# A change to a kernel

A Trainium2 kernel in raw Bass. Each change is traced through the code before it is run; then its result is given, and at the end why.

## The inputs

From the reference program:

~~~python
kernel_name = 'mk_seq_postln_d1_jaxref_r8_513749'
_drawn_inputs = setup_inputs
def setup_inputs(seed: int=0):
    np.random.seed(seed)
    _w = jnp.asarray
    def _L0_attn_setup():
        import jax, jax.numpy as jnp
        import numpy as np
        import math
        FEATURE_DIM = 128
        NUM_HEADS = 16
        HEAD_SIZE = FEATURE_DIM // NUM_HEADS
        key = jax.random.key(seed)
        ks = jax.random.split(key, 5)
        B, T, C = (4, 256, FEATURE_DIM)
        scale = 1.0 / math.sqrt(C)
        x = jax.random.normal(ks[0], (B, T, C), dtype=jnp.float32)
        W_qkv = jax.random.uniform(ks[1], (3 * C, C), jnp.float32, -scale, scale)
        b_qkv = jax.random.uniform(ks[2], (3 * C,), jnp.float32, -scale, scale)
        W_out = jax.random.uniform(ks[3], (C, C), jnp.float32, -scale, scale)
        b_out = jax.random.uniform(ks[4], (C,), jnp.float32, -scale, scale)
        return {'x': x, 'W_qkv': W_qkv, 'b_qkv': b_qkv, 'W_out': W_out, 'b_out': b_out}
    _L0_attn_in = _L0_attn_setup()
    def _L0_ffn_setup():
        import jax, jax.numpy as jnp
        import numpy as np
        NUM_EXPERTS = 8
        TOP_K = 2
        ROUTE_SCALE = 1.0
        DIM = 128
        HID = 128
        B, S = (2, 512)
        key = jax.random.key(seed)
        ks = jax.random.split(key, 9)
        sc = 0.05
        return {'x': jax.random.normal(ks[0], (B, S, DIM), dtype=jnp.float32), 'gate_w': jax.random.normal(ks[1], (NUM_EXPERTS, DIM), dtype=jnp.float32) * sc, 'w1': jax.random.normal(ks[2], (NUM_EXPERTS, HID, DIM), dtype=jnp.float32) * sc, 'w2': jax.random.normal(ks[3], (NUM_EXPERTS, DIM, HID), dtype=jnp.float32) * sc, 'w3': jax.random.normal(ks[4], (NUM_EXPERTS, HID, DIM), dtype=jnp.float32) * sc, 'sw1': jax.random.normal(ks[5], (HID, DIM), dtype=jnp.float32) * sc, 'sw2': jax.random.normal(ks[6], (DIM, HID), dtype=jnp.float32) * sc, 'sw3': jax.random.normal(ks[7], (HID, DIM), dtype=jnp.float32) * sc, 'expert_bias': jnp.zeros((NUM_EXPERTS,), dtype=jnp.float32)}
    _L0_ffn_in = _L0_ffn_setup()
    _d = {'L0_attn_x': _L0_attn_in['x'], 'L0_attn_W_qkv': _L0_attn_in['W_qkv'], 'L0_attn_b_qkv': _L0_attn_in['b_qkv'], 'L0_attn_W_out': _L0_attn_in['W_out'], 'L0_attn_b_out': _L0_attn_in['b_out'], 'L0_ffn_gate_w': _L0_ffn_in['gate_w'], 'L0_ffn_w1': _L0_ffn_in['w1'], 'L0_ffn_w2': _L0_ffn_in['w2'], 'L0_ffn_w3': _L0_ffn_in['w3'], 'L0_ffn_sw1': _L0_ffn_in['sw1'], 'L0_ffn_sw2': _L0_ffn_in['sw2'], 'L0_ffn_sw3': _L0_ffn_in['sw3'], 'L0_ffn_expert_bias': _L0_ffn_in['expert_bias']}
    _x0 = _d['L0_attn_x']
    _d['L0_attn_x'] = jax.random.normal(jax.random.fold_in(jax.random.key(seed), 1), (32, 256, 128), dtype=_x0.dtype)
    del _x0
    return _d
def setup_inputs(seed=0):
    import zlib
    import numpy as np
    out = dict(_drawn_inputs(seed))
    spreads = {'L0_ffn_expert_bias': (0.0, 0.31)}
    factors = {'L0_ffn_gate_w': 2.791}
    for name, (base, spread) in spreads.items():
        noise = np.random.default_rng([zlib.crc32(name.encode()), seed]).standard_normal(out[name].shape)
        drawn = base * np.exp(spread * noise) if base else spread * noise
        out[name] = jnp.asarray(drawn.astype(out[name].dtype))
    for name, factor in factors.items():
        out[name] = (out[name] * factor).astype(out[name].dtype)
    return out
~~~

## The kernel

This version passes the check below. Parts that the changes do not touch are left out, as marked.

~~~python
from contextlib import ExitStack
import numpy as np
import concourse.bass as bass
from concourse import mybir
ALU = mybir.AluOpType
ACT = mybir.ActivationFunctionType
AX_X = mybir.AxisListType.X
F32 = mybir.dt.float32
BF16 = mybir.dt.bfloat16
F32R = mybir.dt.float32r
P = 128
RING = 4
# ... lines 13 to 16 left out
HALF = 64
# ... lines 18 to 32 left out
def attention_moe_layer(nc, x, xT, wqT, wkT, wvT, bq, bk, bv, woT, bo, gateT, ebias, rank, w1T, w3T, w2T, out):
    C, N = xT.shape
    B = 32
    T = N // B
    NT = T // P
    D = 8
    H = C // D
    E = gateT.shape[1]
    NE = E + 1
    TILES = N // P
    SCALE = float(D) ** -0.5
    EPS = 1e-5
    G = 512
    GT = G // P
    GROUPS = N // G
    NC = len(QPART)
    ROWS = NC * D
    PAIRS = H // 2
    assert C == P and H == 16 and NT == 2 and ROWS + 2 <= HALF
    with ExitStack() as ctx:
        def sb(name, shape, dt=F32):
            return ctx.enter_context(nc.sbuf_tensor(name, shape, dt))
        def sem(name):
            return ctx.enter_context(nc.semaphore(name))
# ... lines 57 to 68 left out
        w2_sb = sb("w2_sb", [P, NE, P])
        ident, ident_bf = sb("ident", [P, P]), sb("ident_bf", [P, P], BF16)
        used_first = sb("used_first", [P, P])
        minus_half, ones = sb("minus_half", [P, GT]), sb("ones", [P, NT, 2, PAIRS])
        x1T = sb("x1T", [P, N])
        logits = sb("logits", [P, TILES, E])
# ... lines 75 to 94 left out
        banks = [ctx.enter_context(nc.psum_tensor(f"bank{n}", [P, 512], F32)) for n in range(8)]
# ... lines 96 to 123 left out
        gate_mm, logits_set = sem("gate_mm"), sem("logits_set")
# ... lines 125 to 127 left out
        MAX_BANK, MAX_BACK = three_banks(3)
        EXP_BANK, EXP_BACK = three_banks(9)
# ... lines 130 to 146 left out
        CHUNK = P // E
        CHUNKS = TILES // CHUNK
        EARLY = (CHUNKS - 1) * CHUNK
# ... lines 150 to 152 left out
        def slots(engine, body):
            for s in range(-4, B):
                body(Slot(0, s))
        TAILS = [Slot(0, B + n) for n in range(3)]
        DEPTH = 3
        LAG, HID_LAG = 4, 1
        places = [stack[:].rearrange("p h t -> p (h t)").bitcast(F32)[:, n * G:(n + 1) * G]
                  for stack in q_stack[:2] + k_stack[:2] + q_stack[2:] + k_stack[2:] for n in range(PAIRS * T // 2 // G)]
        places += [sb(f"place{n}", [P, G])[:] for n in range(8)]
        def take(count):
            return [places.pop(0) for _ in range(count)]
        scores, biased, equal, weights, first_sel = (v.rearrange("p (a e) -> p a e", e=E) for v in take(5))
        gated, act, hid, hid_s = (take(DEPTH) for _ in range(4))
        weight_b, weight2_b = ([v[:].rearrange("p j t -> p (j t)") for v in probs[n:n + E]] for n in (0, E))
        weightsT, y_sb, res2 = take(3)
        weightsT, y_sb, res2 = (v.rearrange("p (a c) -> p a c", c=P) for v in (weightsT, y_sb, res2))
        x1_sb = [v.rearrange("p (a c) -> p a c", c=P) for v in take(2)]
        x_hi, x_lo = ([sb(f"x_{part}{r}", [P, G], F32R) for r in range(2)] for part in ("hi", "lo"))
        w_stage = [x1T[:, N - (m + 1) * NE * P:N - m * NE * P].rearrange("p (n c) -> p n c", n=NE) for m in range(2)]
        best = sb("best", [P, TILES])
        stats2, mv2 = sb("stats2", [P, GT, 6]), sb("mv2", [P, GT, 2])
        var_eps2, rstd2 = sb("var_eps2", [P, GT]), sb("rstd2", [P, GT])
        up1_ps, up3_ps, down_ps = banks[0:3], banks[3:6], banks[6:8]
        exp_logits, route_step, weights_T, weightsT_set = (sem(n) for n in ("exp_logits", "route_step", "weights_T", "weightsT_set"))
        route_out = [sem(f"route_out{n}") for n in range(2)]
        weight_in, x1_in = [sem(f"weight_in{e}") for e in range(E)], [sem(f"x1_in{r}") for r in range(2)]
        w_hi_set, w_lo_set, x_hi_set, x_lo_set = (sem(n) for n in ("w_hi_set", "w_lo_set", "x_hi_set", "x_lo_set"))
        gated_set, up_mm, act_set, hid_set, square_set, hids_set, down_mm = (
            sem(n) for n in ("gated_set", "up_mm", "act_set", "hid_set", "square_set", "hids_set", "down_mm"))
# ... lines 182 to 198 stand in the diff
            return g * NE + (n + 1)
        def routed(g, n):
            return g * E + (n if n >= 0 else n + 1)
        def past(g, n):
            return not isinstance(g, int) or g >= n
        block = ctx.enter_context(nc.Block())
        @block.sync
        def _(sp):
            sp.dma_start(wq_sb[:], wqT).then_inc(w_in, 16)
            def load(b):
                sp.dma_start(xT_sb[b.ring][:], xT[:, bass.ds(b.n * T, T)]).then_inc(xT_in[b.ring], 16)
            def route_to_dram(chunks, n):
                sp.wait_ge(weightsT_set, n)
                sp.dma_start(route_dram.rearrange("(c r) e t -> (r e) c t", r=CHUNK)[:, chunks], weightsT[:, chunks]).then_inc(route_out[n - 1], 16)
            def load_weight(g, e):
                sp.dma_start(weight_b[e].rearrange("p (a t) -> p a t", t=P),
                             route_dram[bass.ds(g * GT, GT), e:e + 1, :].rearrange("a e t -> e a t").to_broadcast([P, GT, P])
                             ).then_inc(weight_in[e], 16)
            def keep_rows(b):
                sp.wait_ge(x1_set, b.count(2, 2))
                sp.dma_start(x1_dram[bass.ds(b.n * NT, NT), :, :].rearrange("i p c -> p i c"), x1_new[:]).then_inc(x1_kept, 16)
            load(Batch(0, 0, B))
            for dst, src in ((wk_sb, wkT), (bq_sb, bq), (bk_sb, bk)):
                sp.dma_start(dst[:], src).then_inc(w_in, 16)
            sp.dma_start(wv_sb[:], wvT).then_inc(wv_in, 16)
            def slot(t):
                b = t.stack
                if b.live and b.later(RING):
                    sp.wait_ge(score_mm, b.count(H, H * (1 - RING)))
                elif b.live:
                    sp.wait_ge(k_ones, 2 * (b.c + 1))
                b = t.load
                if b.live:
                    if b.later(RING) and not t.stack.later(RING):
                        sp.wait_ge(v_mm, b.count(1, 1 - RING))
# ... lines 234 to 258 left out
                if b.live:
                    sp.wait_ge(split_step, steps(b, 4))
# ... lines 261 to 265 left out
                    sp.wait_ge(split_step, steps(b, 8))
                    if b.c == 0:
                        sp.wait_ge(q_split_set, 4)
                    for part in range(PARTS):
                        first, count = QPART.index(part), QPART.count(part)
                        sp.dma_start(q_parts_dram[b.ring, :, :, first:first + count].rearrange("h d c t -> (h d) c t"),
                                     q_parts[b.ring % 2][:, part:part + 1, :].to_broadcast([P, count, T])).then_inc(parts_out, 16)
            slots(sp, slot)
            def write_out(g):
                sp.wait_ge(y_set, g * GT)
                sp.dma_start(out[bass.ds(g * GT - GT, GT), :, :].rearrange("i p c -> p i c"), y_sb[:]).then_inc(y_out, 16)
            sp.wait_ge(route_out[0], 16)
            def group(g, r):
                if isinstance(g, int) and g == 2:
                    sp.wait_ge(x1_kept, 16 * B)
                for e in range(E):
                    if past(g, 1):
                        sp.wait_ge(gated_set, g * E + (e - E + 1))
                        sp.wait_ge(square_set, g * E + (e - E + 1))
                    else:
                        sp.wait_ge(av_mm, 4 * (B - 1) + e // 4 + 1)
                    load_weight(g, e)
                    if e == E - 1:
                        if past(g, 2):
                            sp.wait_ge(res2_set, g - 1)
                        sp.dma_start(x1_sb[r][:], x1_dram[bass.ds(g * GT, GT), :, :].rearrange("i p c -> p i c")).then_inc(x1_in[r], 16)
                    if e == E - 1 and isinstance(g, int) and g == 0:
                        keep_rows(TAILS[0].norm)
                    if e == 5 and isinstance(g, int) and g == 1:
# ... lines 295 to 308 stand in the diff
            pool.wait_ge(consts_set, 1)
            pool.affine_select(out=ident[:], in_=ident[:], compare_op=ALU.not_equal, fill=1.0, base=0,
                               pattern=[[-1, P]], channel_multiplier=1).then_inc(consts_set, 1)
            pool.memset(minus_half[:], -0.5).then_inc(consts_set, 1)
            pool.memset(ones[:], 1.0).then_inc(consts_set, 1)
            pool.wait_ge(consts_set, 4)
            pool.tensor_copy(ident_bf[:], ident[:]).then_inc(consts_set, 1)
            columns = ident[:].rearrange("p (g w) -> p g w", w=32)
            pool.tensor_copy(used_first[:, 0:4 * W].rearrange("p (g w) -> p g w", w=W), columns[:, :, 0:W]).then_inc(consts_set, 1)
            pool.tensor_copy(used_first[:, 4 * W:P].rearrange("p (g w) -> p g w", g=4), columns[:, :, W:32]).then_inc(consts_set, 1)
            def split_x(g, r):
                pool.wait_ge(x_hi_set, g + 1)
                pool.tensor_tensor(x_lo[r][:], x1T[:, bass.ds(g * G, G)], x_hi[r][:], ALU.subtract).then_inc(x_lo_set, 1)
            def slot(t):
                rows_and_parts(t)
                keep_transposed(t)
                if t.soft.c == B - 2:
                    split_x(0, 0)
            def keep_transposed(t):
                b = t.norm
# ... lines 329 to 331 left out
            def rows_and_parts(t):
                b = t.neg
                if b.live:
# ... lines 335 to 339 left out
                    pool.tensor_tensor(two[:, :, :, 0, :], negated, ones[:], ALU.mult).then_inc(max_hi_set, 1)
                    pool.wait_ge(max_hi_set, b.count(1, 1))
                    pool.tensor_tensor(two[:, :, :, 1, :], negated, two[:, :, :, 0, :], ALU.subtract).then_inc(max_lo_set, 1)
# ... lines 343 to 359 left out
                if p.live:
                    pool.tensor_copy(k_split[:, 0, :], kf[:]).then_inc(split_step, 1)
                    pool.wait_ge(split_step, steps(p, 1))
                    pool.tensor_tensor(rk[:], kf[:], k_split[:, 0, :], ALU.subtract).then_inc(split_step, 1)
                b = t.norm
                if b.live:
                    pool.wait_ge(eps_set, b.count(1, 1))
                    pool.tensor_tensor(rstd[:], var_eps[:], minus_half[:, 0:NT], ALU.pow).then_inc(rstd_set, 1)
# ... lines 368 to 371 left out
                if p.live:
                    pool.tensor_tensor(k_split[:, 1, :], kf[:], k_split[:, 0, :], ALU.subtract).then_inc(split_step, 1)
                if b.live:
                    for i in range(NT):
                        pool.tensor_scalar(x1_new[:, i, :], res[:, i, :], mv[:, i, 0:1], rstd[:, i:i + 1],
                                           ALU.subtract, ALU.mult).then_inc(x1_set, 1)
                if p.live:
# ... lines 379 to 381 left out
                    pool.tensor_tensor(k_split[:, 2, :], rk[:], k_split[:, 1, :], ALU.subtract).then_inc(split_step, 1)
                if p.live and p.c:
                    pool.tensor_copy(q_split[:, 0, :], qf[:]).then_inc(split_step, 1)
                    pool.wait_ge(split_step, steps(p, 5))
                    pool.tensor_tensor(rq[:], qf[:], q_split[:, 0, :], ALU.subtract).then_inc(split_step, 1)
                    pool.tensor_tensor(q_split[:, 1, :], qf[:], q_split[:, 0, :], ALU.subtract).then_inc(split_step, 1)
                    pool.wait_ge(split_step, steps(p, 7))
                    pool.tensor_tensor(q_split[:, 2, :], rq[:], q_split[:, 1, :], ALU.subtract).then_inc(split_step, 1)
                for m in range(2):
                    for n in range(0, NE, 3):
                        if t.soft.c == split_slot(m, n):
                            pool.wait_ge(w_hi_set, m * (NE // 3) + n // 3 + 1)
                            pool.tensor_tensor(w_lo[m][:, n:n + 3, :], w_stage[m][:, n:n + 3, :], w_hi[m][:, n:n + 3, :],
                                               ALU.subtract).then_inc(w_lo_set, 1)
# ... lines 396 to 403 stand in the diff
                        pool.wait_ge(square_set, g * E + n)
                        pool.tensor_tensor(hid_s[n % DEPTH], hid[n % DEPTH], weight2_b[n - 1],
                                           ALU.mult).then_inc(hids_set, 1)
                    if n == LO_AT and (not isinstance(g, int) or g < GROUPS - 1):
                        split_x(g + 1, 1 - r)
                    if isinstance(g, int) and (g, n) == (0, 2):
                        rows_and_parts(TAILS[1])
                    if isinstance(g, int) and (g, n) == (0, 3):
# ... lines 412 to 423 stand in the diff
                if not isinstance(g, int) or g:
                    act_e.wait_ge(up_mm, (g - 1) * (2 * NE))
                nc.scalar.activation(x_hi[r][:], x1T[:, bass.ds(g * G, G)], ACT.Copy).then_inc(x_hi_set, 1)
            def load_constants():
                for dst, src in ((wo_sb, woT), (bo_sb, bo.to_broadcast([P, C])),
                                 (gate_sb, gateT), (ebias_sb, ebias.to_broadcast([P, E])), (rank_sb, rank.to_broadcast([P, E]))):
                    act_e.dma_start(dst[:], src).then_inc(c_in, 16)
                for half in range(2):
                    act_e.dma_start(bv_dram[HALF * half:HALF * half + HALF].rearrange("(g u d) o -> g u (d o)", g=4, u=2),
                                    bv[0, 0:1, HALF * half:HALF * half + HALF].rearrange("o (u g d) -> (o g) u d", u=2, g=4)).then_inc(bv_out, 16)
            def load_expert(m):
                dst, src = ((w_stage[0], w1T), (w_stage[1], w3T), (w2_sb, w2T))[m]
                act_e.dma_start(dst[:], src).then_inc(expert_in[m], 16)
            def slot(t, first=0, last=H):
                for h in range(first, last):
                    if (t.soft.c, h) == (B - 2, ACT_SPLIT):
# ... lines 440 to 442 left out
                    if b.live:
# ... lines 444 to 446 left out
                        nc.scalar.activation(probs[h][:], score_ps[EXP_BANK[h]][:].rearrange("p (j t) -> p j t", j=NT), ACT.Exp).then_inc(exp_done, 1)
                    if not b.looped and b.c == B - 3 and h == ACT_ROUTE:
                        act_e.wait_ge(logits_set, EARLY // NT)
                        nc.scalar.activation(scores[:, 0:EARLY, :], logits[:, 0:EARLY, :], ACT.Exp, scale=-1.0).then_inc(exp_logits, 1)
# ... lines 451 to 488 left out
                    if b.live and h == ACT_K:
                        if b.c == 0 and not b.looped:
                            act_e.wait_ge(w_in, 16 * 4)
                            nc.scalar.activation(bqs[:], bq_sb[:], ACT.Copy, scale=SCALE).then_inc(bqs_set, 1)
                            act_e.wait_ge(bqs_set, 1)
                        act_e.wait_ge(k_mm, b.count(1, 1))
                        if t.norm.live:
                            act_e.wait_ge(res_set, t.norm.count(1, 1))
# ... lines 497 to 499 left out
                    if b.live and h == ACT_Q:
# ... lines 501 to 505 left out
                        nc.scalar.activation(qf[:], q_place(b), ACT.Identity, bias=bqs[:, 0:1], scale=SCALE).then_inc(qk_f, 1)
                    if b.live and h == 12:
                        for m in range(2):
                            for n in range(0, NE, 3):
# ... lines 510 to 518 left out
                    act_e.wait_ge(bv_out, 16 * 2)
                    act_e.dma_start(bv_sb[:], bv_dram).then_inc(bv_in, 16)
            slots(act_e, slot)
            slot(TAILS[0], 0, 8)
            def square(g, e):
                act_e.wait_ge(weight_in[e], g * 16 + 16)
                if past(g, 1):
                    act_e.wait_ge(hids_set, g * E + (e - E + 1))
                nc.scalar.activation(weight2_b[e], weight_b[e], ACT.Square).then_inc(square_set, 1)
            def group(g, r):
# ... lines 529 to 537 stand in the diff
                        act_e.wait_ge(up_mm, g * (2 * NE) + 1)
                    if past(g, 1) or n >= DEPTH:
                        act_e.wait_ge(hid_set, done(g, n - DEPTH))
# ... lines 541 to 546 stand in the diff
                        slot(TAILS[0], 8, H)
# ... lines 548 to 553 stand in the diff
                if j == 0 and h == 0:
                    pe.wait_ge(max_in[b.ring], b.lap(32, 32))
                if j == 0 and (b.later(1) or h >= EXP_BACK[h]):
                    pe.wait_ge(exp_done, b.count(H, h + 1 - EXP_BACK[h]))
                first, last = HALF * (h % 2), HALF * (h % 2) + ROWS + 2
                mm = pe.matmul(score_ps[EXP_BANK[h]][:, j * T:(j + 1) * T], k_stack[b.ring][first:last, h // 2, j * P:(j + 1) * P],
                               q_stack[b.ring][first:last, h // 2, :], start=True, stop=True)
                if j == NT - 1:
                    mm.then_inc(score_mm, 1)
            def row_maxima_scores(b, h, i):
# ... lines 564 to 568 left out
                first, last = HALF * other, HALF * other + ROWS
                mm = pe.matmul(max_ps[MAX_BANK[h]][:, i * T:(i + 1) * T], q_stack[b.ring][first:last, h // 2, i * P:(i + 1) * P],
                               k_stack[b.ring][first:last, h // 2, :], start=True, stop=True)
                if i == NT - 1:
                    mm.then_inc(max_mm, 1)
            def values(b, quad, j):
                half, u = quad // 2, quad % 2
# ... lines 576 to 581 left out
                for hh in range(4):
                    mm = pe.matmul(av_ps[32 * hh:32 * hh + 32, half * T:(half + 1) * T], v_aug[b.ring][:, 2 * j + half, u, hh, :],
                                   probs[4 * quad + hh][:, j, :], start=(u == 0 and j == 0), stop=(u == 1 and j == 1))
                if j == 1:
                    mm.then_inc(av_mm, 1)
# ... lines 587 to 597 left out
            def routing_by_tile(ps, first, last, n):
                pe.wait_ge(route_step, n * ROUTE_STEPS)
                for c in range(first, last):
                    mm = pe.transpose(ps[:, c * P:(c + 1) * P], weights[:, CHUNK * c:CHUNK * (c + 1), :].rearrange("p a e -> p (a e)"), ident[:])
                mm.then_inc(weights_T, 1)
            def slot(t, first=0, last=PAIRS):
                for p in range(first, last):
# ... lines 605 to 625 left out
                    if b.live and p == PE_YK:
                        if b.c == 0:
                            pe.wait_ge(c_in, 16 * 5)
                        for i in range(NT):
                            mm = pe.matmul(left[:, i * P:(i + 1) * P], attc[:, i * P:(i + 1) * P], wo_sb[:], start=True, stop=True)
# ... lines 631 to 643 left out
                    if b.live and p == PE_VQ:
# ... lines 645 to 647 left out
                        for i in range(NT):
                            mm = pe.matmul(left[:, i * P:(i + 1) * P], xT_sb[b.ring][:, i * P:(i + 1) * P], wv_sb[:], start=True, stop=True)
# ... lines 650 to 661 left out
                    if b.live and p == PE_TOK:
                        pe.wait_ge(att_sb, b.count(1, 1))
                        for i in range(NT):
                            for half in range(2):
                                first = (2 * i + half) * 4 * W
                                mm = pe.transpose(misc[:, first:first + P], attT[:, half, i * P:(i + 1) * P], used_first[:])
                        mm.then_inc(tok_T, 1)
                    b = t.gated
                    if b.live and p == PE_TOK:
                        pe.wait_ge(x1T_set, b.count(1, 1))
                        for i in range(NT):
                            mm = pe.matmul(gate_ps[:, i, :], x1T_new[:, i * P:(i + 1) * P], gate_sb[:], start=True, stop=True)
                        mm.then_inc(gate_mm, 1)
                    b = t.neg
                    if b.live and p == PE_TOK:
# ... lines 677 to 679 left out
                        for i in range(NT):
                            mm = pe.transpose(max_rows_ps[:, i * P:(i + 1) * P],
                                              max_two[b.ring % 2][:, i].rearrange("p u m g -> p (u m g)"), ident_bf[:])
                        mm.then_inc(max_T, 1)
                    if p == PE_BACK:
                        if t.tail.live:
                            pe.wait_ge(att_norm, t.tail.count(1, 1))
                        if t.gated.live:
                            pe.wait_ge(logits_set, t.gated.count(1, 1))
                        if t.neg.live:
                            pe.wait_ge(max_rows_set, t.neg.count(1, 1))
                    b = t.norm
                    if b.live and p == PE_BACK:
                        pe.wait_ge(x1_set, b.count(2, 2))
                        for i in range(NT):
                            mm = pe.transpose(left[:, i * P:(i + 1) * P], x1_new[:, i, :], ident[:])
                        mm.then_inc(x1_T, 1)
                    b = t.tail
                    if b.live and p == PE_BACK:
                        for i in range(NT):
                            mm = pe.transpose(right[:, i * P:(i + 1) * P],
                                              att_tok[:, 8 * i:8 * i + 8].rearrange("p a u d -> p (a u d)"), ident[:])
                        mm.then_inc(back_T, 1)
# ... lines 703 to 708 left out
            slots(pe, slot)
            slot(TAILS[0], 0, PE_TOK)
            pe.wait_ge(w_lo_set, 2 * NE // 3)
            pe.wait_ge(expert_in[2], 16)
            pe.wait_ge(exp_done, H * B)
            pe.wait_ge(weightsT_set, 1)
            def down(g, n, r):
                if n == 0 and past(g, 2):
                    pe.wait_ge(res2_set, g - 1)
                elif n == 0 and g == 0:
# ... lines 719 to 740 stand in the diff
                    if isinstance(g, int) and (g, n) == (0, 1):
                        slot(TAILS[0], PE_TOK, PE_BACK)
                    if isinstance(g, int) and (g, n) == (0, 2):
                        slot(TAILS[0], PE_BACK)
                    if isinstance(g, int) and (g, n) == (0, 3):
                        slot(TAILS[1], 0, PE_TOK)
                    if isinstance(g, int) and (g, n) == (0, 4):
                        slot(TAILS[1], PE_TOK, PE_BACK)
                    if isinstance(g, int) and (g, n) == (0, 6):
                        slot(TAILS[1], PE_BACK)
                    if isinstance(g, int) and (g, n) == (0, 8):
                        slot(TAILS[2])
            groups(pe, group)
            for n in range(LAG):
                down(GROUPS, n - LAG, 1)
        @block.vector
        def _(dve):
# ... lines 758 to 771 left out
            dve.wait_ge(q_split_set, 1)
            nc.vector.tensor_tensor(rq[:], qf[:], q_split[:, 0, :], ALU.subtract).then_inc(q_split_set, 1)
            nc.vector.tensor_tensor(q_split[:, 1, :], qf[:], q_split[:, 0, :], ALU.subtract).then_inc(q_split_set, 1)
            dve.wait_ge(q_split_set, 3)
            nc.vector.tensor_tensor(q_split[:, 2, :], rq[:], q_split[:, 1, :], ALU.subtract).then_inc(q_split_set, 1)
            clear(2)
            clear(3)
            dve.wait_ge(v_clear, 2 * RING)
            step = [0]
            def route(ins):
# ... lines 782 to 801 stand in the diff
            def without_first(a, b):
                tiles = slice(a, b)
                route(nc.vector.scalar_tensor_tensor(biased[:, tiles], first_sel[:, tiles], -3.0e38, biased[:, tiles], ALU.mult, ALU.add))
            def second_choice(a, b):
                without_first(a, b)
                ranked(a, b)
                first_of_ranked(a, b, equal)
            def weights_of_both(a, b):
                tiles = slice(a, b)
                route(nc.vector.tensor_tensor(equal[:, tiles], equal[:, tiles], first_sel[:, tiles], ALU.add))
                route(nc.vector.tensor_tensor(weights[:, tiles], equal[:, tiles], scores[:, tiles], ALU.mult))
                assert step[0] % ROUTE_STEPS == 0
            def routing_to_sbuf(ps, first, last, n):
                dve.wait_ge(weights_T, n)
                nc.vector.tensor_copy(weightsT[:, first:last, :], ps[:, first * P:last * P].rearrange("p (c t) -> p c t", t=P)).then_inc(weightsT_set, 1)
            def slot(t, first=0, last=H):
                for h in range(first, last):
                    if (t.soft.c - B, h) == DVE_ROUTED:
                        routing_to_sbuf(max_ps[2], 0, CHUNKS - 1, 1)
                    if not t.soft.looped and (t.soft.c - B, h) == DVE_SCORES:
                        dve.wait_ge(c_in, 16 * 5)
                        dve.wait_ge(exp_logits, 1)
                        dve.wait_ge(score_mm, H * (B - 2))
                        biased_scores(0, EARLY)
                    if not t.soft.looped and (t.soft.c - B, h) == DVE_FIRST:
                        first_choice(0, EARLY)
                    if not t.soft.looped and (t.soft.c - B, h) == DVE_SECOND:
                        second_choice(0, EARLY)
                    if not t.soft.looped and (t.soft.c - B, h) == DVE_WEIGHTS:
                        weights_of_both(0, EARLY)
                    if t.norm.live and h == DVE_STATS:
                        dve.wait_ge(res_set, t.norm.count(1, 1))
                    if t.norm.live and h == DVE_AGGR:
                        dve.wait_ge(stats_set, t.norm.count(NT, NT))
# ... lines 836 to 892 left out
            def weigh(g, n):
# ... lines 894 to 898 left out
                nc.vector.tensor_tensor(gated[n % DEPTH], up1_ps[n % DEPTH][:], weight_b[e], ALU.mult).then_inc(gated_set, 1)
            def hidden(g, n):
                dve.wait_ge(act_set, done(g, n))
                dve.wait_ge(up_mm, g * (2 * NE) + (2 * n + 2))
                if n == DEPTH:
                    dve.wait_ge(down_mm, done(g, 0))
                elif n > DEPTH or past(g, 1):
                    dve.wait_ge(hids_set, routed(g, n - DEPTH))
                nc.vector.tensor_tensor(hid[n % DEPTH], up3_ps[n % DEPTH][:], act[n % DEPTH], ALU.mult).then_inc(hid_set, 1)
            def stats_of(g, r):
                dve.wait_ge(down_mm, g * NE)
                if past(g, 2):
                    dve.wait_ge(y_set, g * GT - GT)
                if isinstance(g, int):
                    dve.wait_ge(x1_in[r], 16 * ((g - 1) // 2 + 1))
                else:
                    dve.wait_ge(x1_in[r], (g - 1 - r) * 8 + 16)
                nc.vector.tensor_tensor(res2[:], down_ps[r][:].rearrange("p (i c) -> p i c", i=GT), x1_sb[r][:], ALU.add).then_inc(res2_set, 1)
                dve.wait_ge(res2_set, g)
                for i in range(GT):
                    nc.vector.bn_stats(stats2[:, i, :], res2[:, i, :]).then_inc(stats2_set, 1)
            def aggregate(g):
                for i in range(GT):
                    nc.vector.bn_aggr(mv2[:, i, :], stats2[:, i, :]).then_inc(mv2_set, 1)
                dve.wait_ge(mv2_set, g * GT)
                if past(g, 2):
                    dve.wait_ge(rstd2_set, g - 1)
                nc.vector.tensor_scalar(var_eps2[:], mv2[:, :, 1], EPS, None, ALU.add).then_inc(eps2_set, 1)
            def norm(g):
                dve.wait_ge(rstd2_set, g)
                if past(g, 2):
                    dve.wait_ge(y_out, g * 16 - 16)
                for i in range(GT):
                    nc.vector.tensor_scalar(y_sb[:, i, :], res2[:, i, :], mv2[:, i, 0:1], rstd2[:, i:i + 1],
                                            ALU.subtract, ALU.mult).then_inc(y_set, 1)
            def delayed(g, n):
# ... lines 935 to 966 stand in the diff
                    if isinstance(g, int) and (g, n) == (0, 3):
                        slot(TAILS[1], 0, 8)
                    if isinstance(g, int) and (g, n) == (0, 5):
# ... lines 970 to 989 stand in the diff
    from concourse.bass_utils import run_bass_kernel_spmd
    a = {n: np.asarray(v) for n, v in inputs.items()}
    x = a["L0_attn_x"]
    C = x.shape[-1]
    D, P_ = 8, 128
    H = C // D
    E = a["L0_ffn_gate_w"].shape[0]
    wqkv = a["L0_attn_W_qkv"].reshape(H, 3, D, C)
    bqkv = a["L0_attn_b_qkv"].reshape(H, 3, D)
# ... lines 999 to 1003 left out
    arrays = {
# ... lines 1005 to 1015 left out
        "ebias": a["L0_ffn_expert_bias"].reshape(1, E),
        "rank": np.arange(E, 0, -1, dtype=np.float32).reshape(1, E),
# ... lines 1018 to 1028 left out
~~~

## The check

Each version is built for the chip and then run in the instruction-level simulator with its race detector on. The run must end, and the outputs must be finite and agree with the reference within bounds. A version can fail by a data race, a semaphore race, a deadlock, NaN or inf, wrong values, a read of memory that it has not written, or a refusal by the build. The simulator fills memory that was never written with NaN and refuses most reads of bytes that still belong to an earlier tile.

## Change 1, to the kernel above

~~~diff
--- before.py
+++ after.py
@@ -182,17 +182,26 @@
         res2_set, stats2_set, mv2_set, eps2_set, rstd2_set, y_set, y_out = (
             sem(n) for n in ("res2_set", "stats2_set", "mv2_set", "eps2_set", "rstd2_set",
                              "y_set", "y_out"))
+        last_res, last_y = (gated[n].rearrange("p (a c) -> p a c", c=P) for n in range(2))
+        last_stats, last_mv = sb("last_stats", [P, GT, 6]), sb("last_mv", [P, GT, 2])
+        last_eps, last_rstd = sb("last_eps", [P, GT]), sb("last_rstd", [P, GT])
+        last_scaled, last_tokens, last_res_set, last_stats_set, last_mv_set, last_eps_set, last_rstd_set, last_y_set = (
+            sem(n) for n in ("last_scaled", "last_tokens", "last_res_set", "last_stats_set", "last_mv_set", "last_eps_set",
+                             "last_rstd_set", "last_y_set"))
+        HALVES = [slice(n * GT // 2, (n + 1) * GT // 2) for n in range(2)]
         ROUTE_STEPS = 16
-        LATE_ROUTING = 2
+        LATE_FIRST, LATE_LAST = 2, 5
+        WRITTEN = LATE_LAST + 1
         def groups(engine, body):
-            for g in range(4):
+            for g in range(WRITTEN):
                 body(g, g % 2)
-            with engine.Fori(0, (GROUPS - 6) // 2) as i:
-                body(i * 2 + 4, 0)
-                body(i * 2 + 5, 1)
+            with engine.Fori(0, (GROUPS - WRITTEN - 2) // 2) as i:
+                body(i * 2 + WRITTEN, 0)
+                body(i * 2 + (WRITTEN + 1), 1)
             body(GROUPS - 2, 0)
             body(GROUPS - 1, 1)
-        STATS_AT, MEAN_AT, POW_AT, NORM_AT, HI_AT, LO_AT = 6, 7, 8, 1, 3, 4
+        STATS_AT, MEAN_AT, POW_AT, NORM_AT, HI_AT, LO_AT, LAST_POW_AT, LAST_STATS_AT, LAST_MEAN_AT = (
+            6, 7, 8, 1, 3, 4, 6, 3, 5)
         def behind(g, n, lag):
             return None if isinstance(g, int) and (g == 0 and n < lag or g == GROUPS and n >= lag) else n - lag
         def done(g, n):
@@ -295,14 +304,15 @@
                         keep_rows(TAILS[1].norm)
                     if e == 3 and past(g, 3):
                         write_out(g - 2)
-                if isinstance(g, int) and g == LATE_ROUTING + 1:
+                if isinstance(g, int) and g == LATE_LAST:
                     route_to_dram(slice(CHUNKS - 1, CHUNKS), 2)
                     sp.wait_ge(route_out[1], 16)
             groups(sp, group)
             write_out(GROUPS - 2)
             write_out(GROUPS - 1)
-            write_out(GROUPS)
-            sp.wait_ge(y_out, 16 * GROUPS)
+            sp.wait_ge(last_y_set, GT // 2)
+            sp.dma_start(out[N // P - GT:N // P, :, :].rearrange("i p c -> p i c")[:, HALVES[0]], last_y[:, HALVES[0]]).then_inc(y_out, 16)
+            sp.wait_ge(y_out, 16 * GROUPS + 16)
         @block.gpsimd
         def _(pool):
             pool.memset(ident[:], 0.0).then_inc(consts_set, 1)
@@ -396,8 +406,12 @@
             slots(pool, slot)
             rows_and_parts(TAILS[0])
             def group(g, r):
+                last = isinstance(g, int) and g == GROUPS - 1
                 for n in range(NE):
-                    if n:
+                    if last and n == LAST_POW_AT:
+                        pool.wait_ge(eps2_set, g)
+                        pool.tensor_tensor(rstd2[:], var_eps2[:], minus_half[:], ALU.pow).then_inc(rstd2_set, 1)
+                    if n and not (last and n == NE - 1):
                         if past(g, 1) or n > DEPTH:
                             pool.wait_ge(down_mm, done(g, n - DEPTH))
                         pool.wait_ge(hid_set, done(g, n))
@@ -412,12 +426,13 @@
                         keep_transposed(TAILS[0])
                     if isinstance(g, int) and (g, n) == (0, 7):
                         keep_transposed(TAILS[1])
-                    if n == POW_AT and past(g, 1):
+                    if n == POW_AT and past(g, 1) and not last:
                         pool.wait_ge(eps2_set, g)
                         pool.tensor_tensor(rstd2[:], var_eps2[:], minus_half[:], ALU.pow).then_inc(rstd2_set, 1)
             groups(pool, group)
-            pool.wait_ge(eps2_set, GROUPS)
-            pool.tensor_tensor(rstd2[:], var_eps2[:], minus_half[:], ALU.pow).then_inc(rstd2_set, 1)
+            for half, tiles in enumerate(HALVES):
+                pool.wait_ge(last_eps_set, half + 1)
+                pool.tensor_tensor(last_rstd[:, tiles], last_eps[:, tiles], minus_half[:, tiles], ALU.pow).then_inc(last_rstd_set, 1)
         @block.scalar
         def _(act_e):
             def split_x(g, r):
@@ -529,9 +544,6 @@
                 if isinstance(g, int) and g == 1:
                     act_e.wait_ge(x1T_kept, B)
                 for n in range(NE):
-                    if isinstance(g, int) and (g, n) == (LATE_ROUTING, 0):
-                        act_e.wait_ge(logits_set, B)
-                        nc.scalar.activation(scores[:, EARLY:TILES, :], logits[:, EARLY:TILES, :], ACT.Exp, scale=-1.0).then_inc(exp_logits, 1)
                     if n:
                         act_e.wait_ge(gated_set, g * E + n)
                     else:
@@ -541,6 +553,9 @@
                     nc.scalar.activation(act[n % DEPTH], gated[n % DEPTH] if n else up1_ps[0][:], ACT.Silu).then_inc(act_set, 1)
                     if n < E:
                         square(g, n)
+                    if isinstance(g, int) and (g, n) == (LATE_FIRST, 1):
+                        act_e.wait_ge(logits_set, B)
+                        nc.scalar.activation(scores[:, EARLY:TILES, :], logits[:, EARLY:TILES, :], ACT.Exp, scale=-1.0).then_inc(exp_logits, 1)
                     if n == HI_AT and (not isinstance(g, int) or g < GROUPS - 1):
                         split_x(g + 1, 1 - r)
                     if isinstance(g, int) and (g, n) == (0, 2):
@@ -548,6 +563,8 @@
                     if isinstance(g, int) and (g, n) == (0, 6):
                         slot(TAILS[1])
             groups(act_e, group)
+            act_e.wait_ge(last_y_set, GT)
+            act_e.dma_start(out[N // P - GT:N // P, :, :].rearrange("i p c -> p i c")[:, HALVES[1]], last_y[:, HALVES[1]]).then_inc(y_out, 16)
         @block.tensor
         def _(pe):
             def shifted_scores(b, h, j):
@@ -719,22 +736,31 @@
                     pe.wait_ge(att_sb, B)
                 elif n == 0:
                     pe.wait_ge(logits_set, B)
-                if n % NE:
+                closing = isinstance(g, int) and g * NE + n >= (GROUPS - 1) * NE
+                last = isinstance(g, int) and g * NE + n == GROUPS * NE - 1
+                if closing and n == 0:
+                    pe.wait_ge(res2_set, GROUPS - 1)
+                if last:
+                    pe.wait_ge(last_scaled, 1)
+                elif n % NE:
                     pe.wait_ge(hids_set, routed(g, n))
                 else:
                     pe.wait_ge(hid_set, done(g, n))
                 n %= NE
+                firsts = (0, GT // 2) if closing else (0,)
                 for i in range(GT):
-                    mm = pe.matmul(down_ps[r][:, i * P:(i + 1) * P], (hid_s if n else hid)[n % DEPTH][:, i * P:(i + 1) * P], w2_sb[:, n, :],
-                                   start=(n == 0 and i == 0), stop=(n == NE - 1 and i == GT - 1))
+                    if last and i == GT // 2:
+                        mm.then_inc(last_tokens, 1)
+                    mm = pe.matmul(down_ps[r if not closing or i < GT // 2 else 1 - r][:, i * P:(i + 1) * P], (hid_s if n else hid)[n % DEPTH][:, i * P:(i + 1) * P], w2_sb[:, n, :],
+                                   start=(n == 0 and i in firsts), stop=(n == NE - 1 and i + 1 in firsts[1:] + (GT,)))
                 mm.then_inc(down_mm, 1)
             def group(g, r):
                 for n in range(NE):
                     up(g, n, r)
-                    if isinstance(g, int) and (g, n) == (LATE_ROUTING + 1, 1):
-                        pe.wait_ge(res2_set, LATE_ROUTING)
+                    if isinstance(g, int) and (g, n) == (LATE_LAST, 1):
+                        pe.wait_ge(res2_set, LATE_LAST - 1)
                         routing_by_tile(down_ps[1], CHUNKS - 1, CHUNKS, 2)
-                    if isinstance(g, int) and (g, n) == (LATE_ROUTING + 1, LAG):
+                    if isinstance(g, int) and (g, n) == (LATE_LAST, LAG):
                         pe.wait_ge(weightsT_set, 2)
                     if n >= LAG or past(g, 1):
                         down(g, n - LAG, r if n >= LAG else 1 - r)
@@ -782,20 +808,30 @@
                 step[0] += 1
                 ins.then_inc(route_step, 1)
                 dve.wait_ge(route_step, step[0])
-            def ranked(a, b):
+            def highest(a, b):
                 full, tiles = [P, b - a, E], slice(a, b)
                 route(nc.vector.tensor_reduce(best[:, tiles], biased[:, tiles], AX_X, ALU.max))
                 route(nc.vector.tensor_tensor(equal[:, tiles], biased[:, tiles], best[:, tiles].unsqueeze(2).to_broadcast(full), ALU.is_equal))
+            def by_rank(a, b):
+                full, tiles = [P, b - a, E], slice(a, b)
                 route(nc.vector.tensor_tensor(equal[:, tiles], equal[:, tiles], rank_sb[:].unsqueeze(1).to_broadcast(full), ALU.mult))
+            def ranked(a, b):
+                highest(a, b)
+                by_rank(a, b)
             def first_of_ranked(a, b, sel):
                 full, tiles = [P, b - a, E], slice(a, b)
                 route(nc.vector.tensor_reduce(best[:, tiles], equal[:, tiles], AX_X, ALU.max))
                 route(nc.vector.tensor_tensor(sel[:, tiles], equal[:, tiles], best[:, tiles].unsqueeze(2).to_broadcast(full), ALU.is_equal))
-            def biased_scores(a, b):
+            def sigmoid(a, b):
                 tiles = slice(a, b)
                 route(nc.vector.tensor_scalar(scores[:, tiles], scores[:, tiles], 1.0, None, ALU.add))
                 route(nc.vector.reciprocal(scores[:, tiles], scores[:, tiles]))
+            def with_bias(a, b):
+                tiles = slice(a, b)
                 route(nc.vector.tensor_tensor(biased[:, tiles], scores[:, tiles], ebias_sb[:].unsqueeze(1).to_broadcast([P, b - a, E]), ALU.add))
+            def biased_scores(a, b):
+                sigmoid(a, b)
+                with_bias(a, b)
             def first_choice(a, b):
                 ranked(a, b)
                 first_of_ranked(a, b, first_sel)
@@ -935,32 +971,37 @@
                 m = behind(g, n, HID_LAG)
                 if m is not None:
                     hidden(g, m)
-            def late_routing(n):
-                if n == 1:
+            def late_routing(g, n):
+                a, b = EARLY, TILES
+                if (g, n) == (LATE_FIRST, 3):
                     dve.wait_ge(exp_logits, 2)
-                    biased_scores(EARLY, TILES)
-                if n == 2:
-                    ranked(EARLY, TILES)
-                if n == 3:
-                    first_of_ranked(EARLY, TILES, first_sel)
-                if n == 4:
-                    without_first(EARLY, TILES)
-                if n == 5:
-                    ranked(EARLY, TILES)
-                if n == 7:
-                    first_of_ranked(EARLY, TILES, equal)
-                if n == 8:
-                    weights_of_both(EARLY, TILES)
+                    sigmoid(a, b)
+                if (g, n) == (LATE_FIRST, 5):
+                    with_bias(a, b)
+                if (g, n) in ((LATE_FIRST, 7), (LATE_FIRST + 1, 7)):
+                    highest(a, b)
+                if (g, n) in ((LATE_FIRST, 8), (LATE_FIRST + 1, 8)):
+                    by_rank(a, b)
+                if (g, n) == (LATE_FIRST + 1, 3):
+                    first_of_ranked(a, b, first_sel)
+                if (g, n) == (LATE_FIRST + 1, 5):
+                    without_first(a, b)
+                if (g, n) == (LATE_FIRST + 2, 3):
+                    first_of_ranked(a, b, equal)
+                if (g, n) == (LATE_FIRST + 2, 5):
+                    weights_of_both(a, b)
             def group(g, r):
+                last = isinstance(g, int) and g == GROUPS - 1
+                mean_at, stats_at = (LAST_MEAN_AT, LAST_STATS_AT) if last else (MEAN_AT, STATS_AT)
                 for n in range(NE):
-                    if n == MEAN_AT and past(g, 1):
+                    if n == mean_at and past(g, 1):
                         dve.wait_ge(stats2_set, g * GT)
                     if n:
                         weigh(g, n)
-                    if n == MEAN_AT and past(g, 1):
+                    if n == mean_at and past(g, 1):
                         aggregate(g)
                     delayed(g, n)
-                    if past(g, 1) and n == STATS_AT:
+                    if past(g, 1) and n == stats_at:
                         stats_of(g, 1 - r)
                     if isinstance(g, int) and (g, n) == (0, 1):
                         slot(TAILS[0], 8, H)
@@ -970,20 +1011,43 @@
                         slot(TAILS[1], 8, H)
                     if isinstance(g, int) and (g, n) == (0, 8):
                         slot(TAILS[2])
-                    if isinstance(g, int) and g == LATE_ROUTING:
-                        late_routing(n)
-                    if isinstance(g, int) and g == LATE_ROUTING + 1 and n == 2:
+                    if isinstance(g, int):
+                        late_routing(g, n)
+                    if isinstance(g, int) and g == LATE_LAST and n == 2:
                         routing_to_sbuf(down_ps[1], CHUNKS - 1, CHUNKS, 2)
                     if past(g, 2) and n == NORM_AT:
                         norm(g - 1)
             groups(dve, group)
             for n in range(HID_LAG):
                 delayed(GROUPS, n)
+            dve.wait_ge(hid_set, done(GROUPS - 1, NE - 1))
+            dve.wait_ge(square_set, GROUPS * E)
+            dve.wait_ge(down_mm, done(GROUPS - 1, NE - 1 - DEPTH))
+            nc.vector.tensor_tensor(hid_s[(NE - 1) % DEPTH], hid[(NE - 1) % DEPTH], weight2_b[E - 1], ALU.mult).then_inc(last_scaled, 1)
             norm(GROUPS - 1)
-            stats_of(GROUPS, 1)
-            dve.wait_ge(stats2_set, GROUPS * GT)
-            aggregate(GROUPS)
-            norm(GROUPS)
+            def last_rows(half, tiles):
+                if half == 0:
+                    dve.wait_ge(x1_in[1], 16 * (GROUPS // 2))
+                    dve.wait_ge(last_tokens, 1)
+                else:
+                    dve.wait_ge(down_mm, GROUPS * NE)
+                nc.vector.tensor_tensor(last_res[:, tiles], down_ps[1 - half][:].rearrange("p (i c) -> p i c", i=GT)[:, tiles], x1_sb[1][:, tiles],
+                                        ALU.add).then_inc(last_res_set, 1)
+                dve.wait_ge(last_res_set, half + 1)
+                for i in range(tiles.start, tiles.stop):
+                    nc.vector.bn_stats(last_stats[:, i, :], last_res[:, i, :]).then_inc(last_stats_set, 1)
+                dve.wait_ge(last_stats_set, tiles.stop)
+                for i in range(tiles.start, tiles.stop):
+                    nc.vector.bn_aggr(last_mv[:, i, :], last_stats[:, i, :]).then_inc(last_mv_set, 1)
+                dve.wait_ge(last_mv_set, tiles.stop)
+                nc.vector.tensor_scalar(last_eps[:, tiles], last_mv[:, tiles, 1], EPS, None, ALU.add).then_inc(last_eps_set, 1)
+            for half, tiles in enumerate(HALVES):
+                last_rows(half, tiles)
+            for half, tiles in enumerate(HALVES):
+                dve.wait_ge(last_rstd_set, half + 1)
+                for i in range(tiles.start, tiles.stop):
+                    nc.vector.tensor_scalar(last_y[:, i, :], last_res[:, i, :], last_mv[:, i, 0:1], last_rstd[:, i:i + 1],
+                                            ALU.subtract, ALU.mult).then_inc(last_y_set, 1)
 _OUT_SHAPE = (32, 256, 128)
 def kernel(**inputs):
     import concourse.bacc as bacc
~~~

### Trace

1. Hunks in order.
 - Setup: `last_res`/`last_y` alias `gated[0]`/`gated[1]`; four small tiles, eight semaphores, `HALVES`; `LATE_FIRST, LATE_LAST = 2, 5`; `groups` peels 6.
 - sync: chunk 3 goes to DRAM at g=5; the last output is stored in two halves, the first here; final `y_out` wait.
 - gpsimd: in g=15 the pow moves to n=6 and n=8's `hid_s` multiply is dropped; two half pows on `last_rstd`.
 - scalar: late Exp moves to (2,1); stores the second half.
 - tensor: the last group's down product is split over `down_ps[1]` and `down_ps[0]`; `last_tokens`, `last_scaled`; late transposes move to g=5.
 - vector: late routing spreads over g=2..4; stats/mean of g=15 move to n=3/5; new scaled multiply and `last_rows`.

2. Constants and trips. N = 8192, TILES = 64, GT = 4, GROUPS = 16, E = 8, NE = 9, CHUNKS = 4, EARLY = 48. Groups 0..5 are peeled, the loop runs (16-6-2)/2 = 4 trips for 6..13, then 14 and 15. Parity holds. In the loop at g=6, `x1_in[r]` waits (6-1-1)*8+16 = 48, which is three loads of ring 1 (groups 1, 3, 5). All groups are covered once.

3. Is late routing still complete and in order? Calls: (2,3) sigmoid 2 steps, (2,5) bias 1, (2,7) highest 2, (2,8) by_rank 1, (3,3) first 2, (3,5) without 1, (3,7) 2, (3,8) 1, (4,3) 2, (4,5) 2. The total is 16, so `step[0] % ROUTE_STEPS` is 0 and `route_step` reaches 32. Exp runs at ScalarE (2,1) after `logits_set` 32, which DVE completes by (0,8); DVE (2,3) waits `exp_logits` 2, and ScalarE (2,1) needs only DVE (2,1). No cycle.

4. Does the transpose in g=5 hit live PSUM? PE at (5,1) waits `res2_set` 4, set by `stats_of(4, 1)` at DVE (4,6), which reads `down_ps[1]`. Down work at (5,0..3) is group 4's tail with `1 - r` = 0, so `down_ps[0]`. Group 5 starts `down_ps[1]` at n=4 after `pe.wait_ge(weightsT_set, 2)`. DVE (5,2) copies after `weights_T` 2. Sync stores chunk 3 and waits `route_out[1]` before group 6; chunk 3 is first needed by group 12. This closes.

5. The earlier stats in g=15. DVE (15,3) waits `down_mm` 135. PE gives 135 at (15,3) with unit (14,8), which waits `hids_set` 120. Pool (14,8) supplies it from `hid_set` 135, set by DVE at (15,0), and `down_mm` 132 from PE (15,0). Can PE be blocked on DVE before that? The body of `up` is left out; by ring depth its unit 3 reuses unit 0's banks, and `hidden(15,0)` ran at (15,1). `res2` is overwritten after `y_set` 56, given by `norm(14)` at (15,1). `x1_in[0]` needs 16*(14//2+1) = 128, eight even loads.

6. Aggregate at (15,5): waits `stats2_set` 60, `mv2_set` 60, `rstd2_set` 14 (Pool (14,8)). `eps2_set` becomes 15 and Pool at n=6 waits for exactly that. Does Pool stall DVE first? DVE through n=5 needs `hids_set` up to routed(15,1) = 121, a product made at Pool n=1, before the pow. `rstd2` is overwritten after `norm(14)` has read it, since `y_set` 56 precedes `eps2_set` 15 in DVE's stream. No hazard here.

7. Dropped `hid_s` for n=8. `hids_set` now ends at 127. Remaining waits: `square` at g=15 needs at most 120; the final `hidden(16,-1)` needs routed(16,-4) = 125; PE unit (15,7) needs routed(16,-2) = 127. PE unit 143 takes `last_scaled` instead. All are reachable.
 The DVE replacement waits `hid_set` 144 (its own write), `square_set` 128, and `down_mm` done(15,5) = 141, after which unit 5's read of `hid_s[2]` is over; 8 % 3 = 2 and 5 % 3 = 2. PE reaches 141 in its closing loop from `hids_set` 125 only. The operands are float32 SBUF views, legal on VectorE.

8. Split down product. `closing` is true from unit 135: `down(15,0,1)` on. i=0,1 go to `down_ps[1]`, i=2,3 to `down_ps[0]`. `down_ps[1]` is free after `res2_set` 14, `down_ps[0]` after `pe.wait_ge(res2_set, GROUPS - 1)`, reached by DVE (15,3), and PE asks at (15,4). Is one bank left without a bit clear? `firsts = (0, 2)`, so each bank gets `start` at its first matmul in n=0; the Trainium skill's "PSUM — Partial Sum Buffer" says that clears the whole bank's written bits, so i=1 and i=3 overwrite and later n accumulate. Stops fall at i=1 and i=3. The closing loop also passes r=1, so the banks stay the same.

9. Reading half 0 while PE works. `mm.then_inc(last_tokens, 1)` sits on matmul i=1 of unit 143. The Trainium skill's "TensorE: Matmul & The Clock Gate" states matmuls complete in program order, so `down_ps[1]` columns 0:256 are final. PE then writes only `down_ps[0]`, another bank, so there is no bank collision. Half 1 waits `down_mm` 144 and reads `down_ps[0]` columns 256:512, the ones written.

10. Aliases. `last_res` is `gated[0]`, last used by n=6; `last_y` is `gated[1]`, last used by n=7. Could a Silu still read them? `hidden(16,-1)` waits `act_set` done(16,-1) = 144, all Silus of group 15, before DVE writes either. They are 512-wide float32 views, split as four tiles of 128. This suspicion is closed by that wait.

11. The DVE chain in `last_rows`: `last_res_set` half+1, `last_stats_set` 2 then 4, `last_mv_set` 2 then 4, each a waited count, so no read after write on the engine is unguarded. Each statistic is written before its first read. Pool waits `last_eps_set` half+1 and writes `last_rstd`; DVE waits `last_rstd_set` half+1. `x1_sb[1]` waits 128, eight odd loads.

12. Stores. `norm(15)` waits `y_out` 224, fourteen write-outs, the last by `write_out(14)` whose `y_set` 56 is met; no later store can have been issued, since `write_out(15)` needs `y_set` 60 and both halves follow `norm(15)` on DVE. So no mixed increments meet that wait. Sync stores tiles 60:62 after `last_y_set` 2, ScalarE's queue 62:64 after 4. Total `y_out` is 15*16 + 32 = 272 = 16*16+16, the whole sum. DRAM ranges are disjoint.

13. Space: 96 + 32 + 16 + 16 = 160 bytes per partition. Eight semaphores are added; the full count lies partly in omitted lines.

14. Weighing: the riskiest new access is DVE's read of `down_ps[1]` during the final unit, closed by `dve.wait_ge(last_tokens, 1)` and the bank split; next the `gated` aliases, closed by `act_set` 144. No fault was found, so the forecast is that the version passes.

Verdict before the run: it passes the check (chance of passing: 91 in 100).

### Result

The version passed the check. It also gave the right result on a Trainium2 chip.

## Why change 1 passed

A near version failed with a data race:

~~~text
PsumBankConflict: PSUM bank conflict (core 0): DVE READ(bank7) and the earlier PE WRITE(bank7) both use PSUM bank 7, partitions 0-31, and nothing orders them: the earlier instruction is PE instruction #5092 and engine DVE is only synchronized with PE instructions through #5090.
Prior Instruction I-11804 :  PE Matmult out=[dt.float32@bank7_set+384:[[512, 128], [1, 128]]] in=[dt.float32@w2_sb_set+1024:[[1152, 128], [1, 128]], dt.float32@place0_set+384:[[512, 128], [1, 128]]] start_tensor_calc=False stop_tensor_calc=True tile_size=(128, 128) tile_position=(0, 0)  update:S[down_mm]++1
[cut]
~~~

From that version to this one:

~~~diff
--- before.py
+++ after.py
@@ -201,5 +201,6 @@
             body(GROUPS - 2, 0)
             body(GROUPS - 1, 1)
-        STATS_AT, MEAN_AT, POW_AT, NORM_AT, HI_AT, LO_AT, LAST_POW_AT = 6, 7, 8, 1, 3, 4, 6
+        STATS_AT, MEAN_AT, POW_AT, NORM_AT, HI_AT, LO_AT, LAST_POW_AT, LAST_STATS_AT, LAST_MEAN_AT = (
+            6, 7, 8, 1, 3, 4, 6, 3, 5)
         def behind(g, n, lag):
             return None if isinstance(g, int) and (g == 0 and n < lag or g == GROUPS and n >= lag) else n - lag
@@ -736,5 +737,8 @@
                 elif n == 0:
                     pe.wait_ge(logits_set, B)
-                last = isinstance(g, int) and g == GROUPS and n == -1
+                closing = isinstance(g, int) and g * NE + n >= (GROUPS - 1) * NE
+                last = isinstance(g, int) and g * NE + n == GROUPS * NE - 1
+                if closing and n == 0:
+                    pe.wait_ge(res2_set, GROUPS - 1)
                 if last:
                     pe.wait_ge(last_scaled, 1)
@@ -744,9 +748,10 @@
                     pe.wait_ge(hid_set, done(g, n))
                 n %= NE
+                firsts = (0, GT // 2) if closing else (0,)
                 for i in range(GT):
                     if last and i == GT // 2:
                         mm.then_inc(last_tokens, 1)
-                    mm = pe.matmul(down_ps[r][:, i * P:(i + 1) * P], (hid_s if n else hid)[n % DEPTH][:, i * P:(i + 1) * P], w2_sb[:, n, :],
-                                   start=(n == 0 and i == 0), stop=(n == NE - 1 and i == GT - 1))
+                    mm = pe.matmul(down_ps[r if not closing or i < GT // 2 else 1 - r][:, i * P:(i + 1) * P], (hid_s if n else hid)[n % DEPTH][:, i * P:(i + 1) * P], w2_sb[:, n, :],
+                                   start=(n == 0 and i in firsts), stop=(n == NE - 1 and i + 1 in firsts[1:] + (GT,)))
                 mm.then_inc(down_mm, 1)
             def group(g, r):
@@ -987,13 +992,15 @@
                     weights_of_both(a, b)
             def group(g, r):
+                last = isinstance(g, int) and g == GROUPS - 1
+                mean_at, stats_at = (LAST_MEAN_AT, LAST_STATS_AT) if last else (MEAN_AT, STATS_AT)
                 for n in range(NE):
-                    if n == MEAN_AT and past(g, 1):
+                    if n == mean_at and past(g, 1):
                         dve.wait_ge(stats2_set, g * GT)
                     if n:
                         weigh(g, n)
-                    if n == MEAN_AT and past(g, 1):
+                    if n == mean_at and past(g, 1):
                         aggregate(g)
                     delayed(g, n)
-                    if past(g, 1) and n == STATS_AT:
+                    if past(g, 1) and n == stats_at:
                         stats_of(g, 1 - r)
                     if isinstance(g, int) and (g, n) == (0, 1):
@@ -1025,5 +1032,5 @@
                 else:
                     dve.wait_ge(down_mm, GROUPS * NE)
-                nc.vector.tensor_tensor(last_res[:, tiles], down_ps[1][:].rearrange("p (i c) -> p i c", i=GT)[:, tiles], x1_sb[1][:, tiles],
+                nc.vector.tensor_tensor(last_res[:, tiles], down_ps[1 - half][:].rearrange("p (i c) -> p i c", i=GT)[:, tiles], x1_sb[1][:, tiles],
                                         ALU.add).then_inc(last_res_set, 1)
                 dve.wait_ge(last_res_set, half + 1)
~~~

The tightest place is the last group's down product. DVE starts the residual add on the first two token tiles while PE still runs the final unit. That is safe because `down_ps[r if not closing or i < GT // 2 else 1 - r]` sends i = 0, 1 to `down_ps[1]` and i = 2, 3 to `down_ps[0]`. `mm.then_inc(last_tokens, 1)` releases only the first bank, and DVE reads `down_ps[1 - half]`. `firsts = (0, GT // 2)` gives each bank its own `start`, and `pe.wait_ge(res2_set, GROUPS - 1)` frees bank 6 first.

The near version wrote `down_ps[r]` for all four tiles and read `down_ps[1]` for both halves. Its message names bank7 (`down_ps = banks[6:8]`), a PE write at offset 384 (i = 3) with `w2_sb_set+1024` (n = 8) and `update:S[down_mm]++1`. DVE was synchronized only through #5090, two matmuls before #5092, which is i = 1, where `last_tokens` fires. The pair is named, and disjoint columns did not help. The Trainium skill's PSUM page gives the rule: two engines must not touch one bank and quadrant together, whatever the address. With the split, the later matmuls write another bank. The earlier `LAST_STATS_AT` frees that bank, `down_ps[0]`, sooner; `LAST_MEAN_AT` only moves the aggregate up, which reads no PSUM.

The trace in hindsight. The forecast was right. Steps 8 and 9 decided it: the last unit's i = 2, 3 go to `down_ps[0]`, so after `last_tokens` PE no longer writes the bank that DVE reads. Recounted: 16 routing steps, `down_mm` 135 and 141, `hids_set` 127, `y_out` 272, 160 bytes. Step 5 rested on the left-out body of `up`, step 3's "completes by (0,8)" on the left-out logits lines, and step 13 left the full semaphore count open. The pass settles that none of these stops this version, and the chip run gave the right result too.

To carry over. When an early signal lets VectorE read part of a PSUM result while TensorE still writes the rest, check that the remaining matmuls go to another bank, not merely other columns, and that each bank gets its own `start`.
